# A change to a kernel

A Trainium2 kernel in raw Bass. Each change is traced through the code before it is run; then its result is given, and at the end why.

## The inputs

The reference program's inputs, by name, type and shape:

~~~text
x: float32 [2, 512, 128]
ctx_768: float32 [2, 154, 96]
L0_attn_W_zf: float32 [128, 64]
L0_attn_b_zf: float32 [64]
L0_attn_W_hf: float32 [128, 64]
L0_attn_b_hf: float32 [64]
L0_attn_W_zs: float32 [128, 64]
L0_attn_b_zs: float32 [64]
L0_attn_W_hs: float32 [128, 64]
L0_attn_b_hs: float32 [64]
L0_attn_W_g: float32 [128, 128]
L0_attn_b_g: float32 [128]
L0_xattn_Wq: float32 [128, 512]
L0_xattn_Wk: float32 [96, 512]
L0_xattn_Wv: float32 [96, 512]
L0_xattn_Wo: float32 [512, 128]
L0_xattn_bo: float32 [128]
L0_ffn_gate_w: float32 [128, 8]
L0_ffn_ew1: float32 [8, 128, 256]
L0_ffn_ew2: float32 [8, 128, 256]
L0_ffn_ew3: float32 [8, 256, 128]
L0_ffn_sw1: float32 [128, 256]
L0_ffn_sw2: float32 [128, 256]
L0_ffn_sw3: float32 [256, 128]
~~~

## The kernel

This version passes the check below. Parts that the changes do not touch are left out, as marked.

~~~python
import math
from contextlib import ExitStack
import concourse.bass as bass
from concourse import mybir
F32 = mybir.dt.float32
F32R = mybir.dt.float32r
BF16 = mybir.dt.bfloat16
U32 = mybir.dt.uint32
ALU = mybir.AluOpType
ACT = mybir.ActivationFunctionType
AX_X = mybir.AxisListType.X
P = 128
D = 128
BATCH, SEQ = 2, 512
TOK = BATCH * SEQ
TILES = TOK // P
TPB = SEQ // P
CH = 64
CTX, CL = 96, 154
# ... lines 20 to 28 stand in the diff
UNITS = (E + 1) * UPE
# ... lines 30 to 38 stand in the diff
    nc.tensor.matmul(dst, lhs[0], rhs[0], start=start, stop=False, **kw)
    nc.tensor.matmul(dst, lhs[0], rhs[1], start=False, stop=False, **kw)
    return nc.tensor.matmul(dst, lhs[1], rhs[0], start=False, stop=stop, **kw)
def decoder_block(nc, x, ctx_in, w_zf, b_zf, w_hf, b_hf, w_zs, b_zs, w_hs, b_hs, w_g, b_g,
                  w_q, w_k, w_v, w_o, b_o, w_gate, ew1, ew2, ew3, sw1, sw2, sw3, scratch, out):
    with ExitStack() as ctx:
        def sb(name, shape, dt=F32):
            return ctx.enter_context(nc.sbuf_tensor(name, shape, dt))
        def sem(name):
            return ctx.enter_context(nc.semaphore(name))
        bank = [ctx.enter_context(nc.psum_tensor(f"bank{i}", [P, 512], F32)) for i in range(8)]
# ... lines 50 to 56 stand in the diff
        stats = sb("stats", [P, TILES, 6])
        moments = sb("moments", [P, TILES, 2])
        var_eps = sb("var_eps", [P, TILES])
        rstd = sb("rstd", [P, TILES])
        xnT = sb("xnT", [P, TOK])
        x_hi, x_lo = sb("x_hi", [P, TOK], F32R), sb("x_lo", [P, TOK], F32R)
# ... lines 63 to 82 stand in the diff
        probsT = sb("probsT", [P, 2, NCH, P])
        gate_w = sb("gate_w", [P, E])
        gw_hi, gw_lo = sb("gw_hi", [P, E], F32R), sb("gw_lo", [P, E], F32R)
        logits = sb("logits", [P, TILES, E])
# ... lines 87 to 95 left out
        w_raw = [sb(f"w_raw{p}", [P, 3 * H]) for p in range(2)]
        w_hi = [sb(f"w_hi{p}", [P, 3 * H], F32R) for p in range(2)]
        w_lo = [sb(f"w_lo{p}", [P, 3 * H], F32R) for p in range(2)]
# ... lines 99 to 102 left out
        z_bank, h_bank = (bank[6], bank[4]), (bank[7], bank[5])
        x_in = [sem(f"x_in{b}") for b in range(BATCH)]
        wzh_in, wg_in, bias_in, ctx_in_s, bo_in, gw_in = (
            sem(n) for n in ("wzh_in", "wg_in", "bias_in", "ctx_in", "bo_in", "gw_in"))
        wk_in, wv_in, wq_in, wo_in = (sem(n) for n in ("wk_in", "wv_in", "wq_in", "wo_in"))
        consts = sem("consts")
        dve_step = sem("dve_step")
        var_ready, rstd_ready, xn_ready = sem("var_ready"), sem("rstd_ready"), sem("xn_ready")
        xt_mm, xt_evac = sem("xt_mm"), sem("xt_evac")
        z_mm, hh_mm, z_ready, scan_ready = (sem(n) for n in ("z_mm", "hh_mm", "z_ready", "scan_ready"))
# ... lines 113 to 122 stand in the diff
            sem(n) for n in ("s_mm", "max_ready", "exp_done", "inv_ready", "pn_ready"))
        pt_mm, pt0_evac, pt_evac, pv_mm, x2_ready = (
            sem(n) for n in ("pt_mm", "pt0_evac", "pt_evac", "pv_mm", "x2_ready"))
        xt3_mm, xt3_hi, xt3_lo = (sem(n) for n in ("xt3_mm", "xt3_hi", "xt3_lo"))
        logit_mm, logit_read, gap_ready, second_ready = (
            sem(n) for n in ("logit_mm", "logit_read", "gap_ready", "second_ready"))
        w_tok_ready, w_mm, w_rows_ready, w_stored = (
            sem(n) for n in ("w_tok_ready", "w_mm", "w_rows_ready", "w_stored"))
        share_in = [sem(f"share_in{p}") for p in range(2)]
        ew_in = [sem(f"ew_in{p}") for p in range(2)]
        h1_mm, h2_mm, o_mm, sil_ready, prod_ready, hid_ready = (
            sem(n) for n in ("h1_mm", "h2_mm", "o_mm", "sil_ready", "prod_ready", "hid_ready"))
        moe_evac, fin_mm, out_ready, stored = (
            sem(n) for n in ("moe_evac", "fin_mm", "out_ready", "stored"))
# ... lines 137 to 139 left out
        row = lambda v: v.rearrange("(a n) -> a n", a=1)
        block = ctx.enter_context(nc.Block())
        @block.sync
        def _(sp):
            def load_expert(p, a1, a2, a3):
                sp.dma_start(w_raw[p][:, 0:H], a1).then_inc(ew_in[p], 16)
                sp.dma_start(w_raw[p][:, H:2 * H], a2).then_inc(ew_in[p], 16)
                sp.dma_start(w_raw[p][:, 2 * H:3 * H].rearrange("p (c n) -> p c n", c=HC),
                             a3.rearrange("(c p) n -> p c n", p=P)).then_inc(ew_in[p], 16)
            def load_share(p, e):
                sp.dma_start(share[p][:], scratch[bass.ds(e, 1), :].broadcast_to([P, TOK])).then_inc(share_in[p], 16)
            for b in range(BATCH):
                sp.dma_start(x_tok[:, b * TPB:(b + 1) * TPB, :], x_view[b]).then_inc(x_in[b], 16)
            sp.dma_start(wz[:, 0:CH], w_zf).then_inc(wzh_in, 16)
            sp.dma_start(wz[:, CH:P], w_zs).then_inc(wzh_in, 16)
            sp.dma_start(wh[:, 0:CH], w_hf).then_inc(wzh_in, 16)
            sp.dma_start(wh[:, CH:P], w_hs).then_inc(wzh_in, 16)
            sp.dma_start(bz[0:CH, :], col(b_zf)).then_inc(bias_in, 16)
            sp.dma_start(bz[CH:P, :], col(b_zs)).then_inc(bias_in, 16)
            sp.dma_start(bh[0:CH, :], col(b_hf)).then_inc(bias_in, 16)
# ... lines 160 to 188 stand in the diff
                load_share(n % 2, n - 1)
            for b in range(BATCH):
                sp.wait_ge(out_ready, b + 1)
                sp.dma_start(out_view[b], x_tok[:, b * TPB:(b + 1) * TPB, :]).then_inc(stored, 16)
            sp.wait_ge(stored, 16 * BATCH)
        @block.gpsimd
        def _(pool):
# ... lines 196 to 200 left out
            nc.gpsimd.memset(zeros[:], 0.0).then_inc(consts, 1)
# ... lines 202 to 204 left out
            pool.wait_ge(consts, 6)
            def rsqrt(n, t0, t1):
# ... lines 207 to 239 stand in the diff
            nc.gpsimd.tensor_tensor(x_tok[:], x_tok[:], bo_rows[:].unsqueeze(1).broadcast_to([P, TILES, D]),
                                    ALU.add).then_inc(bo_added, 1)
# ... lines 242 to 250 left out
            def weigh(u, k, par, least):
# ... lines 252 to 255 left out
                nc.gpsimd.tensor_tensor(hidden[:, k % 2, :], prod[:, k % 2, :],
                                        share[par][:, n * SEQ:(n + 1) * SEQ], ALU.mult).then_inc(hid_ready, 1)
# ... lines 258 to 262 left out
            with pool.Fori(0, E // 2) as i:
                for par in (1, 0):
                    pool.wait_ge(share_in[par], 16 * i + 16)
                    for k in range(UPE):
                        weigh(8 * i + (UPE * (2 - par) + k), k, par, UPE)
        @block.scalar
        def _(act):
            act.dma_start(ctx_rows[:], ctx_in.rearrange("b l c -> (b l) c").rearrange("(c p) n -> p c n", p=CTX_TILE)
# ... lines 271 to 287 stand in the diff
                                     bias=bz[:, 0:1]).then_inc(z_ready, 1)
            def out_gate(b):
                act.wait_ge(gate_mm, b + 1)
                nc.scalar.activation(gateT[:, b * SEQ:(b + 1) * SEQ], z_bank[b][:], ACT.Sigmoid,
                                     bias=bg[:, 0:1]).then_inc(gate_ready, 1)
            def evac_xt(n, b, dst):
# ... lines 294 to 357 stand in the diff
                    exps(t + 2, 0)
                    exps(t + 2, 1)
            act.preload_act_table(ACT.Silu)
            def silu(u, k, least):
# ... lines 362 to 364 left out
                nc.scalar.activation(sil[:, k % 2, :], bank[k % 2][:], ACT.Silu).then_inc(sil_ready, 1)
            def high_half(u, k, least):
                act.wait_ge(hid_ready, u + 1)
# ... lines 368 to 378 stand in the diff
            def stages(n, par, first, last, uses=None):
                for k in range(UPE):
# ... lines 381 to 391 stand in the diff
            stages(E - 1, 1, False, False, 48 * (E // 2 + 1))
            stages(E, 0, False, True)
            def evac_moe(b):
                act.wait_ge(o_mm, UNITS - 2 + 2 * b)
                copy(moeT[:, b * SEQ:(b + 1) * SEQ], bank[6 + b][:]).then_inc(moe_evac, 1)
# ... lines 397 to 400 left out
        def _(dve):
            steps = [0]
            def step(ins):
                steps[0] += 1
                ins.then_inc(dve_step, 1)
# ... lines 406 to 416 left out
            def normalise(n, t0, t1):
                dve.wait_ge(rstd_ready, n + 1)
                for t in range(t0, t1):
                    ins = nc.vector.tensor_scalar(xn[:, t, :], x_tok[:, t, :], moments[:, t, 0:1],
                                                  rstd[:, t:t + 1], ALU.subtract, ALU.mult)
                ins.then_inc(xn_ready, 1)
            def half(b):
                return slice(b * SEQ, (b + 1) * SEQ)
            for b in range(BATCH):
                dve.wait_ge(x_in[b], 16)
                moments_of(b * TPB, (b + 1) * TPB)
            normalise(0, 0, TPB)
            dve.wait_ge(prep_evac, 1)
# ... lines 430 to 435 stand in the diff
                step(nc.vector.tensor_scalar(decayT[:, half(b)], zT[:, half(b)], -1.0, 1.0, ALU.mult, ALU.add))
                dve.wait_ge(hh_mm, b + 1)
                step(nc.vector.scalar_tensor_tensor(driveT[:, half(b)], h_bank[b][:], bh[:, 0:1], zT[:, half(b)],
                                                    ALU.add, ALU.mult))
# ... lines 440 to 445 stand in the diff
                nc.vector.tensor_tensor(yT[:, half(b)], gateT[:, half(b)], hT[:, half(b)],
                                        ALU.mult).then_inc(y_ready, 1)
            def residual1(b):
                tiles = slice(b * TPB, (b + 1) * TPB)
                dve.wait_ge(ytok_mm, b + 1)
                nc.vector.tensor_tensor(x_tok[:, tiles, :], x_tok[:, tiles, :],
# ... lines 452 to 475 stand in the diff
                for j in range(2):
                    ins = nc.vector.tensor_reduce(neg_max[:, s, 2 * j:2 * j + 2],
                                                  bank[2 * hh + j][:, 0:2 * CL].rearrange("p (h l) -> p h l", l=CL),
                                                  AX_X, ALU.max, negate=True)
                ins.then_inc(max_ready, 1)
            def inverse(t, hh):
                s = 2 * t + hh
                dve.wait_ge(exp_done, s + 1)
# ... lines 484 to 500 stand in the diff
                                        ALU.add).then_inc(x2_ready, 1)
                dve.wait_ge(x2_ready, t + 1)
                moments_of(t, t + 1)
            def split_xt3(t):
                cols = slice(t * P, (t + 1) * P)
                dve.wait_ge(xt3_mm, t + 1)
                nc.vector.tensor_copy(x_hi[:, cols], bank[4 + (t == TILES - 1)][:, 0:P]).then_inc(xt3_hi, 1)
                dve.wait_ge(xt3_hi, t + 1)
                nc.vector.tensor_tensor(x_lo[:, cols], bank[4 + (t == TILES - 1)][:, 0:P], f32(x_hi[:, cols]),
                                        ALU.subtract).then_inc(xt3_lo, 1)
            def top2(t):
                dve.wait_ge(logit_mm, t + 1)
                nc.vector.tensor_copy(logits[:, t, :], bank[6 + t % 2][:, D:D + E]).then_inc(logit_read, 1)
                dve.wait_ge(logit_read, t + 1)
                step(nc.vector.max(top_v[:, t, :], logits[:, t, :]))
                settle()
# ... lines 517 to 523 stand in the diff
            row_max(1, 1)
            inverse(1, 0)
            dve.wait_ge(bo_added, 1)
# ... lines 527 to 553 left out
            def gated_up(u, k, least):
                dve.wait_ge(sil_ready, u + 1)
                dve.wait_ge(h2_mm, u + 1)
                if least >= 2:
                    dve.wait_ge(hid_ready, u - 1)
                nc.vector.tensor_tensor(prod[:, k % 2, :], sil[:, k % 2, :], bank[2 + k % 2][:],
                                        ALU.mult).then_inc(prod_ready, 1)
            def low_half(u, k):
                dve.wait_ge(hi_ready, u + 1)
# ... lines 563 to 569 stand in the diff
            def route_shares():
                dve.wait_ge(second_ready, 1)
# ... lines 572 to 582 left out
                nc.vector.tensor_copy(w_rows[:], bank[4][0:E * TILES, 0:P]).then_inc(w_rows_ready, 1)
            def stages(n, par, first, last):
                for k in range(UPE):
                    u = UPE * n + k
                    least = k if first else UPE + k
                    gated_up(u, k, least)
                    if first and k == 0:
# ... lines 590 to 596 stand in the diff
                stages(2 * i + 1, 1, False, False)
                stages(2 * i + 2, 0, False, False)
            stages(E - 1, 1, False, False)
            stages(E, 0, False, True)
            def residual3(b):
                tiles = slice(b * TPB, (b + 1) * TPB)
                dve.wait_ge(fin_mm, b + 1)
                nc.vector.tensor_tensor(x_tok[:, tiles, :], x_tok[:, tiles, :],
                                        bank[4 + b][:].rearrange("p (t d) -> p t d", d=D), ALU.add).then_inc(out_ready, 1)
            low_half(UNITS - 1, UPE - 1)
            residual3(0)
            residual3(1)
# ... lines 609 to 634 stand in the diff
                    pe.wait_ge(gate_ready, b + 1)
                dst = bank[4 + b] if n < 2 else z_bank[b]
                for t in range(TPB):
                    ins = turn(dst[:, t * P:(t + 1) * P], xn[:, b * TPB + t, :])
                ins.then_inc(xt_mm, 1)
            def gate_inputs(b):
                cols = slice(b * SEQ, (b + 1) * SEQ)
                pe.wait_ge(wzh_in, 64)
                pe.wait_ge(xt_evac, b + 1)
                nc.tensor.matmul(z_bank[b][:], wz[:], xnT[:, cols], start=True, stop=True).then_inc(z_mm, 1)
                nc.tensor.matmul(h_bank[b][:], wh[:], xnT[:, cols], start=True, stop=True).then_inc(hh_mm, 1)
# ... lines 646 to 652 left out
            def turn_y(b):
                pe.wait_ge(y_ready, b + 1)
                pe.wait_ge(scan_ready, b + 1)
# ... lines 656 to 716 stand in the diff
                for j in range(2):
                    h0 = hh * HPU + 2 * j
                    rhs = [a[:, t // TPB, h0:h0 + 2, :].rearrange("p h l -> p (h l)") for a in (A_hi, A_lo)]
# ... lines 720 to 727 stand in the diff
                        pe.wait_ge(pt0_evac, t)
                    if t >= 3:
# ... lines 730 to 746 stand in the diff
                if t < TILES - 1:
                    pe.wait_ge(pt0_evac, min(t + 3, TILES))
                    turn(bank[4][:, 0:P], xn[:, t, :]).then_inc(xt3_mm, 1)
                else:
                    pe.wait_ge(pt_evac, 2 * TILES)
                    turn(bank[5][:, 0:P], xn[:, t, :]).then_inc(xt3_mm, 1)
# ... lines 753 to 760 stand in the diff
                        pe.wait_ge(pt0_evac, t + 1)
                    if c in (4, 8):
                        pe.wait_ge(pt_evac, 2 * t + c // 4)
                    m = rows_of(c)
                    ins = nc.tensor.matmul(bank[6 + t % 2][:, 0:D], probsT[0:m, t % 2, c, :],
                                           U[0:m, t // TPB, c, :], start=(c == 0), stop=(c == NCH - 1))
                if chunks[-1] == NCH - 1:
                    ins.then_inc(pv_mm, 1)
            def route(t):
                if t == 0:
                    pe.wait_ge(gw_split, 2)
                pe.wait_ge(xt3_lo, t + 1)
                pe.wait_ge(x2_ready, t + 1)
                cols = slice(t * P, (t + 1) * P)
                split_product(nc, bank[6 + t % 2][:, D:D + E], (x_hi[:, cols], x_lo[:, cols]),
                              (gw_hi[:], gw_lo[:])).then_inc(logit_mm, 1)
            def up(u, k, par, least):
                n, c = k // HC, k % HC
                cols = slice(n * SEQ, (n + 1) * SEQ)
# ... lines 780 to 782 left out
                for w0, dst, done in ((0, bank[k % 2], h1_mm), (H, bank[2 + k % 2], h2_mm)):
                    part = slice(w0 + c * P, w0 + (c + 1) * P)
                    split_product(nc, dst[:], (w_hi[par][:, part], w_lo[par][:, part]),
                                  (x_hi[:, cols], x_lo[:, cols])).then_inc(done, 1)
            def down(u, k, par):
                n, c = k // HC, k % HC
                part = slice(2 * H + c * P, 2 * H + (c + 1) * P)
                pe.wait_ge(lo_ready, u + 1)
# ... lines 791 to 803 stand in the diff
                    turn_probs(t, 1)
                if t + 2 < TILES:
                    scores(t + 2, 0)
# ... lines 807 to 812 left out
                if t + 2 < TILES:
                    scores(t + 2, 1)
                if 1 <= t <= TILES:
                    attend(t - 1, range(5, NCH))
# ... lines 817 to 823 stand in the diff
            pe.wait_ge(w_tok_ready, 1)
            pe.wait_ge(xt3_lo, TILES)
            turn(bank[4][0:E * TILES, 0:P], w_tok[:].rearrange("p e t -> p (e t)")).then_inc(w_mm, 1)
# ... lines 827 to 831 left out
            up(3, 3, 0, 3)
            down(0, 0, 0)
# ... lines 834 to 850 stand in the diff
                    ins = turn(bank[4 + b][:, t * P:(t + 1) * P], moeT[:, b * SEQ + t * P:b * SEQ + (t + 1) * P])
                ins.then_inc(fin_mm, 1)
# ... lines 853 to 877 left out
~~~

## The check

Each version is built for the chip and then run in the instruction-level simulator with its race detector on. The run must end, and the outputs must be finite and agree with the reference within bounds. A version can fail by a data race, a semaphore race, a deadlock, NaN or inf, wrong values, a read of memory that it has not written, or a refusal by the build. The simulator fills memory that was never written with NaN and refuses most reads of bytes that still belong to an earlier tile.

## Change 1, to the kernel above

~~~diff
--- before.py
+++ after.py
@@ -20,9 +20,9 @@
 CTX_ROWS = BATCH * CL
 HEADS, DH = 8, 64
 INNER = HEADS * DH
-HL = HEADS * CL
-NCH = (HL + P - 1) // P
 HPU = 4
+REST = CL - P
+NCH = HEADS + HEADS // HPU
 E, H = 8, 256
 HC = H // P
 UPE = BATCH * HC
@@ -30,9 +30,17 @@
 EPS = 1e-5
 CTX_CUT = 4
 CTX_TILE = CTX_ROWS // CTX_CUT
-GROUPS = [(0, 4), (4, 4), (8, NCH - 8)]
+GROUPS = [(0, 4), (4, 4), (8, 2)]
+WAKE = 7
+PREP = 22
+PREP_LO = 13
 def rows_of(c):
-    return min(P, HL - c * P)
+    return P if c < HEADS else HPU * REST
+def pairs_of(c):
+    return slice(c * P, (c + 1) * P) if c < HEADS else slice(HEADS * P + (c - HEADS) * HPU * REST,
+                                                             HEADS * P + (c - HEADS + 1) * HPU * REST)
+def lows(r):
+    return 1 if r < 4 else min(r - 2, PREP_LO)
 def f32(ap):
     return ap.bitcast(F32)
 def split_product(nc, dst, lhs, rhs, start=True, stop=True, **kw):
@@ -50,7 +58,7 @@
         ident = sb("ident", [P, P])
         minus_half = sb("minus_half", [P, TILES])
         euler = sb("euler", [P, TILES])
-        zeros = sb("zeros", [1, 512], BF16)
+        zeros = sb("zeros", [P, 512], BF16)
         expert_ids = sb("expert_ids", [P, E])
         x_tok = sb("x_tok", [P, TILES, D])
         xn = sb("xn", [P, TILES, D])
@@ -63,20 +71,23 @@
         wz, wh, wg = sb("wz", [P, P]), sb("wh", [P, P]), sb("wg", [P, P])
         bz, bh, bg = sb("bz", [P, 1]), sb("bh", [P, 1]), sb("bg", [P, 1])
         zT, decayT, driveT = sb("zT", [P, TOK]), sb("decayT", [P, TOK]), sb("driveT", [P, TOK])
-        hT, gateT, yT = sb("hT", [P, TOK]), sb("gateT", [P, TOK]), sb("yT", [P, TOK])
+        hT, yT = sb("hT", [P, TOK]), sb("yT", [P, TOK])
+        gateT = zT
         ctx_rows = sb("ctx_rows", [CTX_TILE, CTX_CUT, CTX])
         ctxT_hi, ctxT_lo = sb("ctxT_hi", [CTX, CTX_ROWS], F32R), sb("ctxT_lo", [CTX, CTX_ROWS], F32R)
         wq, wk, wv = sb("wq", [P, INNER]), sb("wk", [CTX, INNER]), sb("wv", [CTX, INNER])
-        wk_hi, wk_lo = sb("wk_hi", [CTX, INNER], F32R), sb("wk_lo", [CTX, INNER], F32R)
-        wv_hi, wv_lo = sb("wv_hi", [CTX, INNER], F32R), sb("wv_lo", [CTX, INNER], F32R)
         wo = sb("wo", [P, 4, D])
         wqT = sb("wqT", [P, 4, D])
-        kT, vT = sb("kT", [P, 4, CTX_ROWS]), sb("vT", [P, 4, CTX_ROWS])
+        wkT, wvT = sb("wkT", [P, 4, CTX]), sb("wvT", [P, 4, CTX])
+        M_hi, M_lo = sb("M_hi", [CTX, HEADS, D], F32R), sb("M_lo", [CTX, HEADS, D], F32R)
+        N_hi, N_lo = sb("N_hi", [CTX, HEADS, D], F32R), sb("N_lo", [CTX, HEADS, D], F32R)
+        rest_hi = sb("rest_hi", [CTX, BATCH, HPU * (HPU + 1) * REST], F32R)
+        rest_lo = sb("rest_lo", [CTX, BATCH, HPU * (HPU + 1) * REST], F32R)
         A_hi, A_lo = sb("A_hi", [P, BATCH, HEADS, CL], F32R), sb("A_lo", [P, BATCH, HEADS, CL], F32R)
-        UT = sb("UT", [P, BATCH, HEADS, CL])
         U = sb("U", [P, BATCH, NCH, D])
         bo_rows = sb("bo_rows", [P, D])
-        probs = sb("probs", [P, 3, HEADS, CL])
+        exps_tok = sb("exps_tok", [P, 2, HEADS, CL])
+        probs_n = sb("probs_n", [P, 2, HEADS * CL])
         neg_max = sb("neg_max", [P, 2 * TILES, HPU])
         row_sum = sb("row_sum", [P, 2 * TILES, HPU])
         inv_sum = sb("inv_sum", [P, 2 * TILES, HPU])
@@ -113,10 +124,10 @@
         gate_mm, gate_ready, y_ready, ytok_mm, x1_ready = (
             sem(n) for n in ("gate_mm", "gate_ready", "y_ready", "ytok_mm", "x1_ready"))
         prep_mm, prep_evac, prep_lo = sem("prep_mm"), sem("prep_evac"), sem("prep_lo")
-        wkv_hi, wkv_lo, gw_split, first_hi, first_lo = (
-            sem(n) for n in ("wkv_hi", "wkv_lo", "gw_split", "first_hi", "first_lo"))
-        u_mm, u_evac, x_lo_ready, bo_added, w_split_hi, w_split_lo = (
-            sem(n) for n in ("u_mm", "u_evac", "x_lo_ready", "bo_added", "w_split_hi", "w_split_lo"))
+        gw_split, first_hi, first_lo, rest_zero, rest_ready = (
+            sem(n) for n in ("gw_split", "first_hi", "first_lo", "rest_zero", "rest_ready"))
+        x_lo_ready, bo_added, w_split_hi, w_split_lo = (
+            sem(n) for n in ("x_lo_ready", "bo_added", "w_split_hi", "w_split_lo"))
         ones_ready = sem("ones_ready")
         hi_ready, lo_ready = sem("hi_ready"), sem("lo_ready")
         s_mm, max_ready, exp_done, inv_ready, pn_ready = (
@@ -160,29 +171,29 @@
             sp.dma_start(bh[CH:P, :], col(b_hs)).then_inc(bias_in, 16)
             sp.dma_start(bg[:], col(b_g)).then_inc(bias_in, 16)
             sp.dma_start(wg[:], w_g).then_inc(wg_in, 16)
-            sp.dma_start(wq[:], w_q).then_inc(wq_in, 16)
             sp.dma_start(wo[:], w_o.rearrange("(c p) n -> p c n", p=P)).then_inc(wo_in, 16)
             sp.dma_start(gate_w[:], w_gate).then_inc(gw_in, 16)
             load_expert(0, sw1, sw2, sw3)
             load_expert(1, ew1[0], ew2[0], ew3[0])
             sp.dma_start(bo_rows[:], row(b_o).broadcast_to([P, D])).then_inc(bo_in, 16)
-            for n in (2, 3):
-                sp.wait_ge(first_lo, n - 1)
-                load_expert(n % 2, ew1[n - 1], ew2[n - 1], ew3[n - 1])
+            sp.wait_ge(first_lo, 1)
+            load_expert(0, ew1[1], ew2[1], ew3[1])
             sp.wait_ge(w_rows_ready, 1)
             sp.dma_start(scratch.rearrange("e (t p) -> (e t) p", p=P), w_rows[:]).then_inc(w_stored, 16)
             sp.wait_ge(w_stored, 16)
             load_share(1, 0)
+            sp.wait_ge(w_split_lo, 3)
+            load_expert(1, ew1[2], ew2[2], ew3[2])
             sp.wait_ge(hid_ready, UPE)
             load_share(0, 1)
             with sp.Fori(0, 2) as i:
                 for j in range(2):
                     n = 2 * i + (4 + j)
-                    sp.wait_ge(w_split_lo, 6 * i + (3 + 3 * j))
+                    sp.wait_ge(w_split_lo, 6 * i + (6 + 3 * j))
                     load_expert(j, ew1[n - 1], ew2[n - 1], ew3[n - 1])
                     sp.wait_ge(hid_ready, 8 * i + (8 + 4 * j))
                     load_share(1 - j, n - 2)
-            sp.wait_ge(w_split_lo, 15)
+            sp.wait_ge(w_split_lo, 3 * (E - 2))
             load_expert(0, ew1[E - 1], ew2[E - 1], ew3[E - 1])
             for n in (E - 1, E):
                 sp.wait_ge(hid_ready, UPE * (n - 1))
@@ -207,33 +218,43 @@
                 pool.wait_ge(var_ready, n + 1)
                 nc.gpsimd.tensor_tensor(rstd[:, t0:t1], var_eps[:, t0:t1], minus_half[:, t0:t1],
                                         ALU.pow).then_inc(rstd_ready, 1)
-            def low_half(n, dst, src, hi):
-                pool.wait_ge(wkv_hi, n + 1)
-                nc.gpsimd.tensor_tensor(dst, src, f32(hi), ALU.subtract).then_inc(wkv_lo, 1)
             rsqrt(0, 0, TPB)
-            low_half(0, wk_lo[:], wk[:], wk_hi[:])
             rsqrt(1, TPB, TILES)
-            low_half(1, wv_lo[:], wv[:], wv_hi[:])
+            for rest in (rest_hi, rest_lo):
+                nc.gpsimd.memset(f32(rest[:]), 0.0).then_inc(rest_zero, 1)
             pool.wait_ge(gw_in, 16)
             nc.gpsimd.tensor_copy(gw_hi[:], gate_w[:]).then_inc(gw_split, 1)
             pool.wait_ge(gw_split, 1)
             nc.gpsimd.tensor_tensor(gw_lo[:], gate_w[:], f32(gw_hi[:]), ALU.subtract).then_inc(gw_split, 1)
+            pool.wait_ge(prep_lo, 1)
+            pool.wait_ge(rest_zero, 2)
+            for rest, ctxT in ((rest_hi, ctxT_hi), (rest_lo, ctxT_lo)):
+                for b in range(BATCH):
+                    nc.gpsimd.tensor_copy(
+                        rest[:, b, :].rearrange("p (i n) -> p i n", i=HPU)[:, :, 0:REST],
+                        f32(ctxT[:, b * CL + P:(b + 1) * CL]).unsqueeze(1).broadcast_to([CTX, HPU, REST])
+                    ).then_inc(rest_ready, 1)
             nc.gpsimd.memset(share[0][:], 1.0).then_inc(ones_ready, 1)
-            def split_first(p):
-                pool.wait_ge(ew_in[p], 48)
-                nc.gpsimd.tensor_copy(w_hi[p][:], w_raw[p][:]).then_inc(first_hi, 1)
-                pool.wait_ge(first_hi, p + 1)
-                nc.gpsimd.tensor_tensor(w_lo[p][:], w_raw[p][:], f32(w_hi[p][:]), ALU.subtract).then_inc(first_lo, 1)
-            split_first(0)
+            pool.wait_ge(ew_in[0], 48)
+            nc.gpsimd.tensor_copy(w_hi[0][:], w_raw[0][:]).then_inc(first_hi, 1)
+            pool.wait_ge(first_hi, 1)
+            nc.gpsimd.tensor_tensor(w_lo[0][:], w_raw[0][:], f32(w_hi[0][:]), ALU.subtract).then_inc(first_lo, 1)
             rsqrt(2, 0, TPB)
             rsqrt(3, TPB, TILES)
-            split_first(1)
             def normalise(t, hh):
                 s = 2 * t + hh
                 pool.wait_ge(inv_ready, s + 1)
-                view = probs[:, t % 3, hh * HPU:(hh + 1) * HPU, :]
-                nc.gpsimd.tensor_tensor(view, view, inv_sum[:, s, :].unsqueeze(2).broadcast_to([P, HPU, CL]),
-                                        ALU.mult).then_inc(pn_ready, 1)
+                if t >= 2:
+                    pool.wait_ge(pt_mm, 3 * (t - 1))
+                inv = inv_sum[:, s, :].unsqueeze(2)
+                for positions, cols in ((slice(0, P), slice(hh * HPU * P, (hh + 1) * HPU * P)),
+                                        (slice(P, CL), pairs_of(HEADS + hh))):
+                    n = positions.stop - positions.start
+                    ins = nc.gpsimd.tensor_tensor(
+                        probs_n[:, t % 2, cols].rearrange("p (h l) -> p h l", h=HPU),
+                        exps_tok[:, t % 2, hh * HPU:(hh + 1) * HPU, positions],
+                        inv.broadcast_to([P, HPU, n]), ALU.mult)
+                ins.then_inc(pn_ready, 1)
             normalise(0, 0)
             pool.wait_ge(bo_in, 16)
             pool.wait_ge(xn_ready, 4)
@@ -271,17 +292,25 @@
                           ).then_inc(ctx_in_s, 16)
             act.dma_start(wk[:], w_k).then_inc(wk_in, 16)
             act.preload_act_table(ACT.Sigmoid)
+            act.dma_start(wq[:], w_q).then_inc(wq_in, 16)
             act.dma_start(wv[:], w_v).then_inc(wv_in, 16)
             def copy(dst, src, scale=1.0):
                 return nc.scalar.activation(dst, src, ACT.Copy, scale=scale)
             def prep(r, dst, src, scale=1.0):
                 act.wait_ge(prep_mm, r + 1)
                 copy(dst, src, scale).then_inc(prep_evac, 1)
-            def prep_kv(r, kv):
-                prep(r, kv[:, (r - 1) % 4, :], bank[r % 4][:, 0:CTX_ROWS])
-            def prep_merged(r, dst):
-                prep(r, dst[:, :, (r - 10) % HEADS, :],
-                     bank[r % 4][:, 0:CTX_ROWS].rearrange("p (b l) -> p b l", b=BATCH))
+            def prep_turned(r, wT, width, scale=1.0):
+                prep(r, wT[:].rearrange("p c d -> p (c d)"), bank[r % 4][:, 0:width], scale)
+            def prep_mn(r, hi):
+                prep(r, hi[:, r % 2 * HPU:(r % 2 + 1) * HPU, :],
+                     bank[r % 4][0:CTX, :].rearrange("p (h d) -> p h d", d=D))
+            def prep_a(r):
+                prep(r, A_hi[:, :, r - 8, :], bank[r % 4][:, 0:CTX_ROWS].rearrange("p (b l) -> p b l", b=BATCH))
+            def prep_u(r):
+                b, g = divmod(r - 16, 3)
+                c0, n = GROUPS[g]
+                m = rows_of(c0)
+                prep(r, U[0:m, b, c0:c0 + n, :], bank[r % 4][0:m, 0:n * D].rearrange("p (c d) -> p c d", d=D))
             def forget_gate(b):
                 act.wait_ge(z_mm, b + 1)
                 nc.scalar.activation(zT[:, b * SEQ:(b + 1) * SEQ], z_bank[b][:], ACT.Sigmoid,
@@ -294,64 +323,50 @@
                 act.wait_ge(xt_mm, n + 1)
                 src = bank[4 + b] if n < 2 else z_bank[b]
                 copy(dst[:, b * SEQ:(b + 1) * SEQ], src[:]).then_inc(xt_evac, 1)
-            act.wait_ge(wk_in, 16)
-            copy(wk_hi[:], wk[:]).then_inc(wkv_hi, 1)
             prep(0, ctxT_hi[:], bank[0][0:CTX, 0:CTX_ROWS])
+            prep_turned(1, wkT, 4 * CTX)
+            prep_turned(2, wqT, 4 * D, scale=DH ** -0.5)
             evac_xt(0, 0, xnT)
-            prep_kv(1, kT)
+            prep_turned(3, wvT, 4 * CTX)
             evac_xt(1, 1, xnT)
-            act.wait_ge(wv_in, 16)
-            copy(wv_hi[:], wv[:]).then_inc(wkv_hi, 1)
             act.wait_ge(bias_in, 80)
             forget_gate(0)
-            prep_kv(2, kT)
+            prep_mn(4, M_hi)
             forget_gate(1)
-            prep_kv(3, kT)
-            prep_kv(4, kT)
+            prep_mn(5, M_hi)
+            prep_mn(6, N_hi)
+            prep_mn(7, N_hi)
             out_gate(0)
-            prep_kv(5, vT)
-            prep_kv(6, vT)
+            prep_a(8)
+            prep_a(9)
             out_gate(1)
             act.preload_act_table(ACT.Exp)
-            prep_kv(7, vT)
-            prep_kv(8, vT)
-            prep(9, wqT[:].rearrange("p c d -> p (c d)"), bank[1][:], scale=DH ** -0.5)
-            for r in range(10, 18):
-                prep_merged(r, A_hi)
+            for r in range(10, 16):
+                prep_a(r)
+            for r in range(16, 19):
+                prep_u(r)
             evac_xt(2, 0, x_hi)
-            for r in range(18, 26):
-                prep_merged(r, UT)
+            for r in range(19, 22):
+                prep_u(r)
+            evac_xt(3, 1, x_hi)
             def exps(t, hh):
                 s = 2 * t + hh
                 act.wait_ge(max_ready, s + 1)
-                if t >= 3:
-                    act.wait_ge(pt_mm, 3 * (t - 2))
+                if t >= 2:
+                    act.wait_ge(pn_ready, s - 3)
                 for q in range(HPU):
-                    ins = nc.scalar.activation(probs[:, t % 3, hh * HPU + q, :],
+                    ins = nc.scalar.activation(exps_tok[:, t % 2, hh * HPU + q, :],
                                                bank[2 * hh + q // 2][:, (q % 2) * CL:(q % 2 + 1) * CL], ACT.Exp,
                                                bias=neg_max[:, s, q:q + 1], accum_out=row_sum[:, s, q:q + 1])
                 ins.then_inc(exp_done, 1)
-            def evac_u(b):
-                for g, (c0, n) in enumerate(GROUPS):
-                    act.wait_ge(u_mm, 3 * b + g + 1)
-                    src = h_bank[(3 * b + g) % 2]
-                    if g < 2:
-                        copy(U[:, b, c0:c0 + n, :], src[:].rearrange("p (c d) -> p c d", d=D)).then_inc(u_evac, 1)
-                    else:
-                        copy(U[:, b, 8, :], src[:, 0:D])
-                        copy(U[0:rows_of(9), b, 9, :], src[0:rows_of(9), D:2 * D]).then_inc(u_evac, 1)
             def evac_pt(t):
                 act.wait_ge(pt_mm, 3 * t + 1)
                 if t >= 2:
                     act.wait_ge(pv_mm, t - 1)
                 copy(probsT[:, t % 2, 0:4, :], bank[4][:].rearrange("p (c d) -> p c d", d=P)).then_inc(pt0_evac, 1)
-            exps(0, 0)
-            exps(0, 1)
-            evac_u(0)
-            evac_xt(3, 1, x_hi)
-            exps(1, 0)
-            evac_u(1)
-            exps(1, 1)
+            for t in range(2):
+                exps(t, 0)
+                exps(t, 1)
             for t in range(TILES):
                 evac_pt(t)
                 if t + 2 < TILES:
@@ -368,11 +383,12 @@
                 if least >= 4:
                     act.wait_ge(o_mm, u - 3)
                 copy(hid_hi[:, k, :], hidden[:, k % 2, :]).then_inc(hi_ready, 1)
-            def split_next(n, k, par, uses):
+            def split_next(n, k, par, uses, first):
                 if k == 1:
                     act.wait_ge(ew_in[par], uses)
-                    act.wait_ge(h2_mm, UPE * n)
-                if k == 3:
+                    if not first:
+                        act.wait_ge(h2_mm, UPE * n)
+                if k == 3 and not first:
                     act.wait_ge(o_mm, UPE * n)
                 part = slice((k - 1) * H, k * H)
                 copy(w_hi[par][:, part], w_raw[par][:, part]).then_inc(w_split_hi, 1)
@@ -381,11 +397,11 @@
                     u = UPE * n + k
                     least = k if first else UPE + k
                     silu(u, k, least)
-                    if k >= 1 and not first and not last:
-                        split_next(n, k, 1 - par, uses)
+                    if k >= 1 and not last:
+                        split_next(n, k, 1 - par, uses, first)
                     if least >= 1:
                         high_half(u - 1, (k - 1) % UPE, least - 1)
-            stages(0, 0, True, False)
+            stages(0, 0, True, False, 48)
             with act.Fori(0, E // 2 - 1) as i:
                 stages(2 * i + 1, 1, False, False, 48 * i + 96)
                 stages(2 * i + 2, 0, False, False, 48 * i + 96)
@@ -430,6 +446,12 @@
             nc.vector.tensor_tensor(ctxT_lo[:], bank[0][0:CTX, 0:CTX_ROWS], f32(ctxT_hi[:]),
                                     ALU.subtract).then_inc(prep_lo, 1)
             normalise(1, TPB, TILES)
+            def low_half_mn(r):
+                dve.wait_ge(prep_evac, r + 1)
+                hi, lo = (M_hi, M_lo) if r < 6 else (N_hi, N_lo)
+                heads = slice(r % 2 * HPU, (r % 2 + 1) * HPU)
+                nc.vector.tensor_tensor(lo[:, heads, :], bank[r % 4][0:CTX, :].rearrange("p (h d) -> p h d", d=D),
+                                        f32(hi[:, heads, :]), ALU.subtract).then_inc(prep_lo, 1)
             dve.wait_ge(bias_in, 80)
             for b in range(BATCH):
                 dve.wait_ge(z_ready, b + 1)
@@ -440,6 +462,7 @@
                 settle()
                 nc.vector.tensor_tensor_scan(hT[:, half(b)], decayT[:, half(b)], driveT[:, half(b)], 0.0,
                                              ALU.mult, ALU.add).then_inc(scan_ready, 1)
+                low_half_mn(4 + b)
             def gated(b):
                 dve.wait_ge(gate_ready, b + 1)
                 dve.wait_ge(scan_ready, b + 1)
@@ -452,24 +475,31 @@
                                         h_bank[b][:].rearrange("p (t d) -> p t d", d=D), ALU.add).then_inc(x1_ready, 1)
                 dve.wait_ge(x1_ready, b + 1)
                 moments_of(b * TPB, (b + 1) * TPB)
-            def low_half_a(h):
-                dve.wait_ge(prep_evac, 10 + h + 1)
-                nc.vector.tensor_tensor(A_lo[:, :, h, :],
-                                        bank[(10 + h) % 4][:, 0:CTX_ROWS].rearrange("p (b l) -> p b l", b=BATCH),
-                                        f32(A_hi[:, :, h, :]), ALU.subtract).then_inc(prep_lo, 1)
+            def low_half_a(r):
+                dve.wait_ge(prep_evac, r + 1)
+                nc.vector.tensor_tensor(A_lo[:, :, r - 8, :],
+                                        bank[r % 4][:, 0:CTX_ROWS].rearrange("p (b l) -> p b l", b=BATCH),
+                                        f32(A_hi[:, :, r - 8, :]), ALU.subtract).then_inc(prep_lo, 1)
             def low_half_x(b):
                 dve.wait_ge(xt_evac, 2 + b + 1)
                 nc.vector.tensor_tensor(x_lo[:, half(b)], z_bank[b][:], f32(x_hi[:, half(b)]),
                                         ALU.subtract).then_inc(x_lo_ready, 1)
+            low_half_mn(6)
+            low_half_mn(7)
             gated(0)
+            low_half_a(8)
+            low_half_a(9)
             gated(1)
             residual1(0)
+            low_half_a(10)
             normalise(2, 0, TPB)
             residual1(1)
+            low_half_a(11)
             normalise(3, TPB, TILES)
-            for h in range(HEADS):
-                low_half_a(h)
+            for r in range(12, 16):
+                low_half_a(r)
             low_half_x(0)
+            low_half_x(1)
             def row_max(t, hh):
                 s = 2 * t + hh
                 dve.wait_ge(s_mm, s + 1)
@@ -484,17 +514,12 @@
                 nc.vector.reciprocal(inv_sum[:, s, :], row_sum[:, s, :]).then_inc(inv_ready, 1)
             def evac_pt(t, g):
                 c0, n = GROUPS[g]
+                m = rows_of(c0)
                 dve.wait_ge(pt_mm, 3 * t + g + 1)
                 if g == 1 and t >= 2:
                     dve.wait_ge(pv_mm, t - 1)
-                src = bank[5]
-                if g == 1:
-                    nc.vector.tensor_copy(probsT[:, t % 2, c0:c0 + n, :],
-                                          src[:].rearrange("p (c d) -> p c d", d=P)).then_inc(pt_evac, 1)
-                else:
-                    nc.vector.tensor_copy(probsT[:, t % 2, 8, :], src[:, 0:P])
-                    nc.vector.tensor_copy(probsT[0:rows_of(9), t % 2, 9, :],
-                                          src[0:rows_of(9), P:2 * P]).then_inc(pt_evac, 1)
+                nc.vector.tensor_copy(probsT[0:m, t % 2, c0:c0 + n, :],
+                                      bank[5][0:m, 0:n * P].rearrange("p (c d) -> p c d", d=P)).then_inc(pt_evac, 1)
             def residual2(t):
                 dve.wait_ge(pv_mm, t + 1)
                 nc.vector.tensor_tensor(x_tok[:, t, :], x_tok[:, t, :], bank[6 + t % 2][:, 0:D],
@@ -517,7 +542,6 @@
                 step(nc.vector.max_index(top_i[:, t, :], top_v[:, t, :], logits[:, t, :]))
             row_max(0, 0)
             row_max(0, 1)
-            low_half_x(1)
             inverse(0, 0)
             row_max(1, 0)
             inverse(0, 1)
@@ -563,7 +587,7 @@
                 nc.vector.tensor_tensor(hid_lo[:, k, :], hidden[:, k % 2, :], f32(hid_hi[:, k, :]),
                                         ALU.subtract).then_inc(lo_ready, 1)
             def split_next(n, k, par):
-                dve.wait_ge(w_split_hi, 3 * n + (k - 3))
+                dve.wait_ge(w_split_hi, 3 * n + k)
                 part = slice((k - 1) * H, k * H)
                 nc.vector.tensor_tensor(w_lo[par][:, part], w_raw[par][:, part], f32(w_hi[par][:, part]),
                                         ALU.subtract).then_inc(w_split_lo, 1)
@@ -590,7 +614,7 @@
                         route_shares()
                     if least >= 1:
                         low_half(u - 1, (k - 1) % UPE)
-                    if k >= 1 and not first and not last:
+                    if k >= 1 and not last:
                         split_next(n, k, 1 - par)
             stages(0, 0, True, False)
             with dve.Fori(0, E // 2 - 1) as i:
@@ -609,26 +633,53 @@
         @block.tensor
         def _(pe):
             pe.wait_ge(consts, 6)
+            for _ in range(WAKE):
+                nc.tensor.matmul(bank[7][:], zeros[:, 0:P], zeros[:], start=True, stop=True)
             def turn(dst, src, n=P):
                 return nc.tensor.transpose(dst, src, ident[0:n, 0:n])
             def prep_wait(r):
                 if r >= 4:
                     pe.wait_ge(prep_evac, r - 3)
-                if r == 4:
-                    pe.wait_ge(prep_lo, 1)
-                if 14 <= r < 22:
-                    pe.wait_ge(prep_lo, r - 12)
-            def project_ctx(r, hi, lo):
-                c = slice((r - 1) % 4 * P, ((r - 1) % 4 + 1) * P)
+                    pe.wait_ge(prep_lo, lows(r - 4))
+            def turn_weight(r, w, loaded, n):
+                pe.wait_ge(loaded, 16)
+                for c in range(4):
+                    ins = turn(bank[r][:, c * n:(c + 1) * n], w[:, c * P:(c + 1) * P], n)
+                ins.then_inc(prep_mm, 1)
+            def merge(r, wT, w, evacs):
+                pe.wait_ge(prep_evac, evacs)
                 prep_wait(r)
-                split_product(nc, bank[r % 4][:, 0:CTX_ROWS], (hi[:, c], lo[:, c]),
+                for i in range(HPU):
+                    h = r % 2 * HPU + i
+                    rows = slice((h % 2) * DH, (h % 2 + 1) * DH)
+                    ins = nc.tensor.matmul(bank[r % 4][0:CTX, i * D:(i + 1) * D], wT[rows, h // 2, :],
+                                           w[rows, h // 2, :], start=True, stop=True)
+                ins.then_inc(prep_mm, 1)
+            def project_a(r):
+                pe.wait_ge(prep_lo, 2 if r < 12 else 3)
+                prep_wait(r)
+                split_product(nc, bank[r % 4][:, 0:CTX_ROWS], (M_hi[:, r - 8, :], M_lo[:, r - 8, :]),
                               (ctxT_hi[:], ctxT_lo[:])).then_inc(prep_mm, 1)
-            def merge(r, w, kv):
-                h = (r - 10) % HEADS
+            def project_u(r):
+                b, g = divmod(r - 16, 3)
                 prep_wait(r)
-                rows = slice((h % 2) * DH, (h % 2 + 1) * DH)
-                nc.tensor.matmul(bank[r % 4][:, 0:CTX_ROWS], w[rows, h // 2, :], kv[rows, h // 2, :],
-                                 start=True, stop=True).then_inc(prep_mm, 1)
+                if r == 16:
+                    pe.wait_ge(prep_lo, 5)
+                if g < 2:
+                    rows, heads = slice(b * CL, b * CL + P), slice(g * HPU, (g + 1) * HPU)
+                    ins = split_product(nc, bank[r % 4][:], (ctxT_hi[:, rows], ctxT_lo[:, rows]),
+                                        [a[:, heads, :].rearrange("p h d -> p (h d)") for a in (N_hi, N_lo)])
+                else:
+                    pe.wait_ge(rest_ready, 4)
+                    m = HPU * REST
+                    for q in range(HEADS // HPU):
+                        for i in range(HPU):
+                            h = q * HPU + i
+                            ins = split_product(nc, bank[r % 4][0:m, q * D:(q + 1) * D],
+                                                [a[:, b, i * m:(i + 1) * m] for a in (rest_hi, rest_lo)],
+                                                (N_hi[:, h, :], N_lo[:, h, :]),
+                                                start=(i == 0), stop=(i == HPU - 1))
+                ins.then_inc(prep_mm, 1)
             def turn_tiles(n, b):
                 pe.wait_ge(xn_ready, n + 1)
                 if n >= 2:
@@ -656,61 +707,45 @@
                 for t in range(TPB):
                     ins = turn(h_bank[b][:, t * P:(t + 1) * P], yT[:, b * SEQ + t * P:b * SEQ + (t + 1) * P])
                 ins.then_inc(ytok_mm, 1)
-            def turn_u(b):
-                flat = UT[:, b, :, :].rearrange("p h l -> p (h l)")
-                for g, (c0, n) in enumerate(GROUPS):
-                    q = 3 * b + g
-                    if q == 0:
-                        pe.wait_ge(prep_evac, 26)
-                        pe.wait_ge(x1_ready, 2)
-                    if q >= 2:
-                        pe.wait_ge(u_evac, q - 1)
-                    for c in range(c0, c0 + n):
-                        m = rows_of(c)
-                        ins = turn(h_bank[q % 2][0:m, (c - c0) * P:(c - c0) * P + P], flat[:, c * P:c * P + m])
-                    ins.then_inc(u_mm, 1)
             pe.wait_ge(ctx_in_s, 16)
             for c in range(CTX_CUT):
                 ins = turn(bank[0][0:CTX, c * CTX_TILE:(c + 1) * CTX_TILE], ctx_rows[:, c, :], CTX_TILE)
             ins.then_inc(prep_mm, 1)
+            turn_weight(1, wk, wk_in, CTX)
+            turn_weight(2, wq, wq_in, P)
             turn_tiles(0, 0)
-            pe.wait_ge(wkv_lo, 1)
-            pe.wait_ge(prep_lo, 1)
-            project_ctx(1, wk_hi, wk_lo)
+            turn_weight(3, wv, wv_in, CTX)
             turn_tiles(1, 1)
             gate_inputs(0)
-            project_ctx(2, wk_hi, wk_lo)
+            merge(4, wkT, wqT, 3)
             gate_inputs(1)
-            project_ctx(3, wk_hi, wk_lo)
-            project_ctx(4, wk_hi, wk_lo)
+            merge(5, wkT, wqT, 3)
+            pe.wait_ge(wo_in, 16)
+            merge(6, wvT, wo, 4)
+            merge(7, wvT, wo, 4)
             out_gate(0)
-            pe.wait_ge(wkv_lo, 2)
-            project_ctx(5, wv_hi, wv_lo)
-            project_ctx(6, wv_hi, wv_lo)
+            project_a(8)
+            project_a(9)
             out_gate(1)
-            project_ctx(7, wv_hi, wv_lo)
-            project_ctx(8, wv_hi, wv_lo)
+            project_a(10)
             turn_y(0)
-            pe.wait_ge(wq_in, 16)
-            prep_wait(9)
-            for c in range(4):
-                ins = turn(bank[1][:, c * P:(c + 1) * P], wq[:, c * P:(c + 1) * P])
-            ins.then_inc(prep_mm, 1)
+            project_a(11)
             turn_y(1)
-            pe.wait_ge(prep_evac, 10)
-            for r in range(10, 18):
-                merge(r, wqT, kT)
+            for r in range(12, 16):
+                project_a(r)
+            for r in range(16, 19):
+                project_u(r)
             turn_tiles(2, 0)
-            pe.wait_ge(wo_in, 16)
-            for r in range(18, 26):
-                merge(r, wo, vT)
+            for r in range(19, 22):
+                project_u(r)
+            turn_tiles(3, 1)
             def scores(t, hh):
                 s = 2 * t + hh
                 if t >= 1:
                     pe.wait_ge(exp_done, s - 1)
                 elif hh == 0:
-                    pe.wait_ge(prep_evac, 26)
-                    pe.wait_ge(prep_lo, 9)
+                    pe.wait_ge(prep_evac, PREP)
+                    pe.wait_ge(prep_lo, PREP_LO)
                 if t % TPB == 0 and hh == 0:
                     pe.wait_ge(x_lo_ready, 1 + t // TPB)
                 cols = slice(t * P, (t + 1) * P)
@@ -720,8 +755,9 @@
                     ins = split_product(nc, bank[2 * hh + j][:, 0:2 * CL], (x_hi[:, cols], x_lo[:, cols]), rhs)
                 ins.then_inc(s_mm, 1)
             def turn_probs(t, g):
+                if g < 2:
+                    pe.wait_ge(pn_ready, 2 * t + g + 1)
                 if g == 0:
-                    pe.wait_ge(pn_ready, 2 * t + 2)
                     if t == 0:
                         pe.wait_ge(x_lo_ready, 2)
                     if t >= 1:
@@ -730,17 +766,16 @@
                         pe.wait_ge(xt3_lo, t - 2)
                 if g == 1:
                     if t == 0:
-                        pe.wait_ge(u_evac, 6)
+                        pe.wait_ge(x1_ready, 2)
                     else:
                         pe.wait_ge(pt_evac, 2 * t)
                 if g == 2:
                     pe.wait_ge(pt_evac, 2 * t + 1)
                 c0, n = GROUPS[g]
-                flat = probs[:, t % 3, :, :].rearrange("p h l -> p (h l)")
                 for c in range(c0, c0 + n):
                     m = rows_of(c)
                     ins = turn(bank[4 if g == 0 else 5][0:m, (c - c0) * P:(c - c0) * P + P],
-                               flat[:, c * P:c * P + m])
+                               probs_n[:, t % 2, pairs_of(c)])
                 ins.then_inc(pt_mm, 1)
             def turn_tile3(t):
                 pe.wait_ge(xn_ready, 4 + t + 1)
@@ -753,8 +788,6 @@
             def attend(t, chunks):
                 for c in chunks:
                     if c == 0:
-                        if t == 0:
-                            pe.wait_ge(u_evac, 6)
                         if t >= 2:
                             pe.wait_ge(x2_ready, t - 1)
                             pe.wait_ge(logit_read, t - 1)
@@ -791,13 +824,9 @@
                 split_product(nc, bank[6 + n][:], (w_hi[par][:, part], w_lo[par][:, part]),
                               (hid_hi[:, k, :], hid_lo[:, k, :]), start=False, stop=False,
                               skip_group_check=True).then_inc(o_mm, 1)
-            scores(0, 0)
-            scores(0, 1)
-            turn_u(0)
-            turn_tiles(3, 1)
-            scores(1, 0)
-            turn_u(1)
-            scores(1, 1)
+            for t in range(2):
+                scores(t, 0)
+                scores(t, 1)
             for t in range(TILES + 2):
                 if t < TILES:
                     turn_probs(t, 0)
@@ -817,7 +846,7 @@
                 if t >= 2:
                     route(t - 2)
                 if t == TILES:
-                    pe.wait_ge(first_lo, 2)
+                    pe.wait_ge(first_lo, 1)
                     pe.wait_ge(exp_done, 2 * TILES)
                     up(0, 0, 0, 0)
             up(1, 1, 0, 1)
@@ -834,17 +863,15 @@
             def stages(n, par, thirds):
                 for k in range(UPE):
                     u = UPE * n + k
-                    if k == 0 and thirds is not None:
+                    if k == 0:
                         pe.wait_ge(w_split_lo, thirds + 2)
                     up(u, k, par, UPE)
-                    if k == 3 and thirds is not None:
+                    if k == 3:
                         pe.wait_ge(w_split_lo, thirds + 3)
                     down(u - 3, (k - 3) % UPE, par if k == 3 else 1 - par)
-            stages(1, 1, None)
-            with pe.Fori(0, E // 2 - 1) as i:
-                stages(2 * i + 2, 0, 6 * i)
-                stages(2 * i + 3, 1, 6 * i + 3)
-            stages(E, 0, 3 * (E - 2))
+            with pe.Fori(0, E // 2) as i:
+                stages(2 * i + 1, 1, 6 * i)
+                stages(2 * i + 2, 0, 6 * i + 3)
             def turn_moe(b):
                 pe.wait_ge(moe_evac, b + 1)
                 for t in range(TPB):
~~~

### Trace

1. Hunks in order.
 - Constants: NCH = 10, REST = 26, GROUPS, `rows_of`, `pairs_of`, `lows`.
 - Buffers: `zeros` becomes [P, 512]. `gateT = zT`. kT, vT, UT, probs and the wk/wv halves go. wkT, wvT, M, N, rest, exps_tok and probs_n come.
 - Semaphores: wkv_*, u_* go; rest_zero and rest_ready come.
 - sync: wq load moves to the scalar queue; expert reload waits shift by one stage.
 - gpsimd: rest tensors built, first split for `w_raw[0]` only, `normalise` writes probs_n.
 - scalar: preps 0..21 in banks r % 4, new exps waits, stage-0 `split_next`.
 - vector: low halves of M, N, A; PSUM evacuation by group.
 - tensor: seven warming matmuls into bank 7, `merge`, `project_a`, `project_u`, new waits.

2. Space. Added per partition: wkT/wvT 3072, M/N 16384, rest 8320, exps_tok and probs_n 19712, in all 47488 B. Removed: gateT 4096, halves 8192, kT/vT 9856, UT 9856, probs 14784, in all 46784 B. Growth is 704 B; several allocations are left out, so no total can be formed.

3. Do the warming matmuls read written bytes? `nc.gpsimd.memset(zeros[:], 0.0)` covers all 128 partitions and `pe.wait_ge(consts, 6)` precedes them. Bank 7 is next written by PE itself.

4. Prep ring. Round r waits `prep_evac, r - 3` and `lows(r - 4)`. prep_lo values: ctxT 1, M 2 and 3, N 4 and 5, A 6..13. Round 8 needs lows(4) = 2, round 16 needs lows(12) = 10, round 19 needs 13. ACT issues preps 0..21 in order. Each reused bank has been read by both ACT and DVE.

5. Shapes. `turn_weight(1, wk, wk_in, CTX)` gives four [128, 96] blocks, 384 columns. `merge` gives [96, 128] per head; four heads fill one bank. `project_a` contracts 96 rows. `rest` holds 520 columns per batch: block i sits at 130i, and the slice starts at 104i, so the offset is 26i inside 104 columns. That is the block layout for U chunks 8 and 9. `pairs_of` ends at 1024 + 208 = 1232. The q = 1 start flag clears bits only after q = 0 has finished, so its data stays.

6. `merge` alternates partitions 0-63 and 64-127 for even and odd heads into one bank. Can different row tiles collide? The Trainium skill's PSUM page says different row tiles may not access one bank at the same time and that software must keep them apart. Nothing separates the four matmuls: `ins.then_inc(prep_mm, 1)` sits on the last only. Formerly each `merge` call wrote one head into its bank. Whether the simulator's detector models this is not stated; it remains a hazard of the chip.

7. The alias `gateT = zT`. Writers: `forget_gate(b)` and `out_gate(b)` on ACT. Readers: decayT and driveT on DVE, then `gated`. Must ACT's second write to half 0 wait for DVE's `scalar_tensor_tensor(driveT...zT[:, half(b)])`?
 - ACT order: forget_gate(0), prep_mn(4), forget_gate(1), prep_mn(5), (6), (7), out_gate(0). Its only own wait is `act.wait_ge(gate_mm, b + 1)`.
 - prep_mn(7) waits prep_mm 8. PE's merge(4..7) wait prep_evac 3 or 4 and `lows(0..3)` = 1. prep_lo 1 is ctxT_lo, issued by DVE before the z loop.
 - So no printed wait carries DVE's decay or drive of half 0 to ACT. prep_lo reaches 2 only at `low_half_mn(4)`, after the scan, and PE first waits for it at project_a(8), after its out_gate(0).

8. Half 1: out_gate(1) on ACT follows prep_a(9), which needs project_a(9), which needs lows(5) = 3. That comes from low_half_mn(5), issued after `settle()` for b = 1. So half 1 is ordered and half 0 is not. The body of PE's out_gate is left out. It was written when gateT had its own memory, so the bank it fills (z_bank, freed by z_ready on ACT) gave no need of a DVE wait. On the printed lines the write and DVE's reads are unordered.

9. `rest` zeros are written through an f32 view, then F32R is written over parts. The waits `rest_zero, 2` and `rest_ready, 4` order them. Whether the builder wants F32R producers the Trainium skill does not say.

10. Attention. exps(2, 0), s = 4, waits pn_ready 1, which is normalise(0, 0) having read that slot. normalise(2) waits pt_mm 3, all groups of tile 0. turn_probs group 0 waits 2t + 1, group 1 waits 2t + 2. U is covered by `prep_evac, PREP` = 22 in scores. Bank 4 is covered by x_lo_ready 2, bank 5 by x1_ready 2.

11. Experts. w_split_lo counts 3(n + 1) after stage n. PE stage 1 waits 2 and 3; stage 8 waits 23 and 24. Reload n = 4 waits 6, n = 8 waits 18. ew_in: stage 0 uses 48, i = 0 uses 96, stage 7 uses 240. DVE waits `3 * n + k`. All agree.

12. No wait cycle shows: PE's turn_y(1) needs gated(1), which needs low_half_a(9), whose project precedes it on PE. x1, rstd and xn follow in order.

13. Forecast: the counts and shapes look sound. The fault ranked first is the reuse of zT for the gate, where ACT's out_gate(0) has no printed order after DVE's reads of half 0. The row-tile sharing in `merge` is a second hazard of the same kind. A data race is expected, with doubt left because PE's out_gate body is left out.

Verdict before the run: it fails with a data race (chance of passing: 36 in 100).

### Result

The version failed with a data race.

~~~text
PsumBankConflict: PSUM bank conflict (core 0): PE WRITE(bank0) and the earlier PE WRITE(bank0) both use PSUM bank 0, partitions 0-31, and nothing orders them: the earlier instruction is PE instruction #34 and engine PE is only synchronized with PE instructions through #23. PSUM collision: two Tensor Engine matmuls from different row tiles (stationary operands at SBUF partitions 0 and 64, tiling mode 64x128) write the same PSUM bank quadrant (partitions 0-95 and 0-95) without ordering. The PE array runs different row tiles of one tiling mode concurrently; on trn2 this is NRT error 1004 (PSUM_COLLISION) at 4 or more fp32 columns per matmul and silently wrong sums at 1-2 columns.
Prior Instruction I-1379 :  PE Matmult wait:S[prep_lo]>=1 out=[dt.float32@bank0_set:[[512, 96], [1, 128]]] in=[dt.float32@wqT_set:[[512, 64], [1, 128]], dt.float32@wkT_set:[[384, 64], [1, 96]]] start_tensor_calc=True stop_tensor_calc=True tile_size=(64, 128) tile_position=(0, 0) 
Current Instruction I-1380 :  PE Matmult out=[dt.float32@bank0_set+128:[[512, 96], [1, 128]]] in=[dt.float32@wqT_set+32768:[[512, 64], [1, 128]], dt.float32@wkT_set+24576:[[384, 64], [1, 96]]] start_tensor_calc=True stop_tensor_calc=True tile_size=(64, 128) tile_position=(64, 0) 
~~~

## Trying a fix

Step 6: round 4 of `merge` puts heads 0 and 1 (I-1379, I-1380; partitions 0 and 64) into bank 0, unordered. Each bank needs one row tile, so each round takes one parity of heads, with no stall. On the printed lines, step 7's zT reuse needs a `scan_ready` wait.

~~~diff
--- before.py
+++ after.py
@@ -303,5 +303,5 @@
                 prep(r, wT[:].rearrange("p c d -> p (c d)"), bank[r % 4][:, 0:width], scale)
             def prep_mn(r, hi):
-                prep(r, hi[:, r % 2 * HPU:(r % 2 + 1) * HPU, :],
+                prep(r, hi[:].rearrange("p (i q) d -> p i q d", q=2)[:, :, r % 2, :],
                      bank[r % 4][0:CTX, :].rearrange("p (h d) -> p h d", d=D))
             def prep_a(r):
@@ -318,4 +318,5 @@
             def out_gate(b):
                 act.wait_ge(gate_mm, b + 1)
+                act.wait_ge(scan_ready, b + 1)
                 nc.scalar.activation(gateT[:, b * SEQ:(b + 1) * SEQ], z_bank[b][:], ACT.Sigmoid,
                                      bias=bg[:, 0:1]).then_inc(gate_ready, 1)
@@ -449,8 +450,8 @@
             def low_half_mn(r):
                 dve.wait_ge(prep_evac, r + 1)
-                hi, lo = (M_hi, M_lo) if r < 6 else (N_hi, N_lo)
-                heads = slice(r % 2 * HPU, (r % 2 + 1) * HPU)
-                nc.vector.tensor_tensor(lo[:, heads, :], bank[r % 4][0:CTX, :].rearrange("p (h d) -> p h d", d=D),
-                                        f32(hi[:, heads, :]), ALU.subtract).then_inc(prep_lo, 1)
+                hi, lo = [a[:].rearrange("p (i q) d -> p i q d", q=2)[:, :, r % 2, :]
+                          for a in ((M_hi, M_lo) if r < 6 else (N_hi, N_lo))]
+                nc.vector.tensor_tensor(lo, bank[r % 4][0:CTX, :].rearrange("p (h d) -> p h d", d=D),
+                                        f32(hi), ALU.subtract).then_inc(prep_lo, 1)
             dve.wait_ge(bias_in, 80)
             for b in range(BATCH):
@@ -651,5 +652,5 @@
                 prep_wait(r)
                 for i in range(HPU):
-                    h = r % 2 * HPU + i
+                    h = 2 * i + r % 2
                     rows = slice((h % 2) * DH, (h % 2 + 1) * DH)
                     ins = nc.tensor.matmul(bank[r % 4][0:CTX, i * D:(i + 1) * D], wT[rows, h // 2, :],
~~~

Rounds 4 and 6 use only partitions 0-63, rounds 5 and 7 only 64-127, each in its own bank. `project_a(9)` now needs round 5, which `prep_wait(9)` covers with `prep_evac` 6 and `prep_lo` 3; U waits for both N rounds. The scan wait closes no cycle, since the ACT and PE work that DVE needs for the scans is all earlier. The risks are the strided head views and a fault in left-out lines or the F32R zeros; passing is more likely than not. Chance of passing: 77 in 100.

The patched version passed the check.

The run confirms that one row tile per bank removes the reported conflict; the patched version was not run on a chip. The head regrouping cures the fault and gives up no printed part of the change. For half 1 the `scan_ready` wait adds no order, since step 8 shows that half ordered already. For half 0, "needs a `scan_ready` wait" rests on PE's left-out `out_gate` body, so the need is not proven.

## Why change 1 failed

The rule is in the Trainium skill's PSUM page: different row tiles may not access one PSUM bank at the same time, and software must keep them apart. Disjoint columns do not help, and a chip would raise the collision error at this width. Before the change each `merge` call wrote one matmul into its bank, and `prep_wait` awaited evacuation before the bank was used again.

The trace in hindsight. The outcome was forecast rightly, but with the wrong leading cause: steps 7, 8 and 13 put the `zT` alias first. Step 6 held the real fault, yet step 13 made it "a second hazard".

Steps 7 and 8 rested on the left-out body of PE's `out_gate`; the claim that it "gave no need of a DVE wait" was a guess, and the printed lines cannot show whether that body orders half 0. The patched version adds a wait at that place, so its pass does not show whether the alias ever raced.

Step 4 is false in "Each reused bank has been read by both ACT and DVE": the banks of rounds 1 to 3 and of rounds 16 and 17 are used again by later rounds after a read by ACT alone.

The failing run settles step 6's doubt: the detector does model row tiles. The pass settles step 9's: the build accepts the F32R tensors as they are written.

To carry over. When a change packs several matmuls with fewer than 128 contraction rows into one PSUM bank, check the start partition of each stationary operand: different row tiles of one tiling mode writing the same bank quadrant need ordering, even at disjoint columns.
